# A change to a kernel

A Trainium2 kernel in Tile. Each change is traced through the code before it is run; then its result is given, and at the end why.

## The inputs

The reference program's inputs, by name, type and shape:

~~~text
L0_attn_x: float32 [2, 1024, 512]
L0_attn_Wq: float32 [512, 512]
L0_attn_bq: float32 [512]
L0_attn_Wk: float32 [128, 512]
L0_attn_bk: float32 [128]
L0_attn_Wv: float32 [128, 512]
L0_attn_bv: float32 [128]
L0_attn_Wo: float32 [512, 512]
L0_attn_bo: float32 [512]
L0_ffn_gate_w: float32 [1408, 512]
L0_ffn_up_w: float32 [1408, 512]
L0_ffn_down_w: float32 [512, 1408]
L0_ffn_gate_s: float32 [1408]
L0_ffn_up_s: float32 [1408]
L0_ffn_down_s: float32 [512]
~~~

## The kernel

This version passes the check below.

~~~python
import math
import concourse.bass as bass
import concourse.tile as tile
from concourse import mybir
from concourse.masks import make_identity
F32 = mybir.dt.float32
F32R = mybir.dt.float32r
AF = mybir.ActivationFunctionType
ALU = mybir.AluOpType
AX = mybir.AxisListType
PSUM = bass.MemoryType.PSUM
DRAM = bass.MemoryType.DRAM
P = 128
B, T, D = 2, 1024, 512
HQ, HKV, HD = 32, 8, 16
G = HQ // HKV
E = 32
INTER = 1408
NT = T // P
NC = D // P
NF = INTER // P
W = D + 2 * HKV * HD
QK = D + HKV * HD
KV = D + HKV * HD
HALF = 512
NH = T // HALF
TH = HALF // P
SCALE = 1.0 / math.sqrt(HD)
EPS = 1e-5
UNITS = [(b, qh, g) for b in range(B) for qh in range(NH) for g in range(HKV)]
US = NT
STEPS = len(UNITS) * US
QS = HKV * US
LEAD = 11
def attn_ffn_kernel(tc, x, wqkv, bqkv, wo, bo, rope, wg, wu, wd, gs, us, ds, out):
    nc = tc.nc
    def pool(name, bufs=1, **kw):
        return tc.alloc_tile_pool(name=name, bufs=bufs, **kw)
    base = pool("base")
    dram = pool("dram", space=DRAM)
    dram2 = pool("dram2", 2, space=DRAM)
    ap1 = pool("ap1")
    ap2 = pool("ap2", 2)
    ap3 = pool("ap3", 3)
    ap4 = pool("ap4", 4)
    wp = pool("wp", side="right")
    qp1 = pool("qp1", side="right")
    qp2 = pool("qp2", 2, side="right")
    qp4 = pool("qp4", 4, side="right")
    ps_q = pool("ps_q", 4, space=PSUM)
    ps_a0 = pool("ps_a0", 4, space=PSUM)
    psf = [(ps_q, "pf")]
    def bank(name, shape=(P, HALF)):
        p, tag = psf[0]
        return p.tile(list(shape), F32, tag=tag, name=name)
    ident = base.tile([P, P], F32, name="ident")
    make_identity(nc, ident)
    wqkv_sb = qp1.tile([P, NC, W], F32, name="wqkv_sb")
    bcol = qp1.tile([P, QK // P], F32, name="bcol")
    bv_sb = qp1.tile([P, W - KV], F32, name="bv_sb")
    rope_sb = qp1.tile([P, NT, 2, HD], F32, name="rope_sb")
    XS = {}
    def load_x(b, t):
        if b == 0:
            if t % TH == 0:
                XS["first"] = ap2.tile([P, TH, D], F32, tag="prob", name="xs0")
            XS[b, t] = XS["first"][:, t % TH, :]
        else:
            XS[b, t] = qp4.tile([P, D], F32, tag="xs", name="xs")
        nc.sync.dma_start(out=XS[b, t], in_=x[b, t * P : (t + 1) * P, :])
    def load_wqkv(n0, n1):
        nc.sync.dma_start(out=wqkv_sb[:, :, n0:n1], in_=wqkv[:, :, n0:n1])
    nc.sync.dma_start(out=rope_sb, in_=rope)
    for t in range(TH):
        load_x(0, t)
    for t in range(TH, NT):
        load_x(0, t)
    load_wqkv(D, KV)
    nc.sync.dma_start(out=bcol, in_=bqkv[:, 0:QK].rearrange("o (m p) -> p (o m)", p=P))
    load_wqkv(0, P)
    load_wqkv(KV, W)
    nc.sync.dma_start(out=bv_sb, in_=bqkv[:, KV:W].to_broadcast([P, W - KV]))
    load_wqkv(P, D)
    wo_sb = base.tile([P, NC, D], F32, name="wo_sb")
    bo_sb = base.tile([P, D], F32, name="bo_sb")
    dsb = base.tile([P, D], F32, name="dsb")
    gst = base.tile([P, NF], F32, name="gst")
    ust = base.tile([P, NF], F32, name="ust")
    gs2 = base.tile([P, NF], F32, name="gs2")
    mhalf = base.tile([P, 1], F32, name="mhalf")
    nc.gpsimd.memset(mhalf, -0.5)
    wg_sb = wp.tile([P, NC, INTER], F32, name="wg_sb")
    wu_sb = wp.tile([P, NC, INTER], F32, name="wu_sb")
    def load_weights():
        for c in range(NC):
            nc.sync.dma_start(out=wg_sb[:, c, :], in_=wg[:, c, :])
            nc.sync.dma_start(out=wu_sb[:, c, :], in_=wu[:, c, :])
        nc.sync.dma_start(out=wo_sb, in_=wo)
        nc.sync.dma_start(out=bo_sb, in_=bo.to_broadcast([P, D]))
        nc.sync.dma_start(out=dsb, in_=ds.to_broadcast([P, D]))
        nc.sync.dma_start(out=gst, in_=gs)
        nc.sync.dma_start(out=ust, in_=us)
        nc.gpsimd.tensor_scalar(gs2, gst, 0.5, None, ALU.mult)
    qT, kT = [], []
    for b in range(B):
        qT_b = dram.tile([NH, 2, 2 * D, HALF], F32, name=f"qT{b}")
        kT_b = dram.tile([2 * HKV * HD, T], F32, name=f"kT{b}")
        qT.append(qT_b)
        kT.append(kT_b)
    vas, mts = [], []
    for b in range(B):
        va = ap1.tile([P, NT, HKV, HD, 2], F32, name=f"va{b}")
        nc.gpsimd.memset(va, 1.0)
        vas.append(va)
    ones = ap1.tile([P, P], F32R, name="ones")
    nc.gpsimd.memset(ones.bitcast(F32), 1.0)
    for i in range(2):
        mt = ap1.tile([P, HALF], F32R, name=f"mt{i}")
        nc.gpsimd.memset(mt.bitcast(F32), 0.0)
        mts.append(mt)
    later = {}
    now = [0]
    def after(n, f):
        later.setdefault(now[0] + n, []).append(f)
    XT, QB = {}, {}
    swap = [(i ^ (HD // 2)) for i in range(E)]
    cosT = qp1.tile([P, T], F32, name="cosT")
    sinT = qp1.tile([P, T], F32, name="sinT")
    def rope_turn():
        rep = qp1.tile([P, NT * 2, P // HD, HD], F32, name="rep")
        nc.vector.tensor_copy(
            rep,
            rope_sb.rearrange("p t s d -> p (t s) d")
            .unsqueeze(2)
            .to_broadcast([P, NT * 2, P // HD, HD]),
        )
        for i, tab in enumerate((cosT, sinT)):
            for half in range(NH):
                pt = bank("pt")
                for t in range(TH):
                    row = rep[:, (half * TH + t) * 2 + i, :, :]
                    nc.tensor.transpose(
                        pt[:, t * P : (t + 1) * P],
                        row.rearrange("p h d -> p (h d)"),
                        ident,
                    )
                nc.scalar.copy(tab[:, half * HALF : (half + 1) * HALF], pt)
    def x_turn(b, t):
        half = t // TH
        if t % TH == 0:
            XT[b, half] = qp2.tile([P, NC, HALF], F32, tag="xT", name="xT")
        xs = XS.pop((b, t))
        pt = bank("pt", (P, NC, P))
        for c in range(NC):
            nc.tensor.transpose(pt[:, c, :], xs[:, c * P : (c + 1) * P], ident)
        to = XT[b, half][:, :, (t % TH) * P : (t % TH + 1) * P]
        if b == 0 and t % 2:
            nc.vector.tensor_copy(to, pt)
        else:
            nc.scalar.copy(to, pt)
    def qk_block(b, half, m, c0=0, c1=NC, fast=False):
        if c0 == 0:
            QB["p"] = bank("pq")
        pq = QB["p"]
        for c in range(c0, c1):
            nc.tensor.matmul(
                pq,
                wqkv_sb[:, c, m * P : (m + 1) * P],
                XT[b, half][:, c, :],
                start=c == 0,
                stop=c == NC - 1,
            )
        if c1 < NC:
            return
        ns = slice(half * HALF, (half + 1) * HALF)
        q = qp2.tile([P, HALF], F32, tag="q", name="q")
        rot = qp1.tile([P, HALF], F32, tag="rot", name="rot")
        t1 = qp1.tile([P, HALF], F32, tag="t1", name="t1")
        hi = qp2.tile([P, HALF], F32R, tag="hi", name="hi")
        lo = qp2.tile([P, HALF], F32R, tag="lo", name="lo")
        nc.scalar.activation(q, pq, AF.Identity, bias=bcol[:, m : m + 1])
        e = nc.vector if fast else nc.gpsimd
        nc.gpsimd.tensor_tensor(t1, q, cosT[:, ns], ALU.mult)
        def rest():
            nc.vector.stream_shuffle(rot, q, swap)
            e.tensor_tensor(rot, rot, sinT[:, ns], ALU.mult)
            e.tensor_tensor(t1, t1, rot, ALU.add)
            (nc.scalar.copy if fast else nc.gpsimd.tensor_copy)(hi, t1)
            e.tensor_tensor(lo, t1, hi.bitcast(F32), ALU.subtract)
        def store():
            for i, h in enumerate((hi, lo)):
                if m == D // P:
                    nc.sync.dma_start(
                        out=kT[b].rearrange("(p r) n -> p r n", r=2)[:, i, ns], in_=h.bitcast(F32)
                    )
                else:
                    nc.sync.dma_start(
                        out=qT[b][half, i, m * 2 * P : (m + 1) * 2 * P, :].rearrange(
                            "(p r) n -> p r n", r=2
                        ),
                        in_=h.bitcast(F32).unsqueeze(1).to_broadcast([P, 2, HALF]),
                    )
        if fast:
            rest()
            store()
        else:
            after(1, rest)
            after(3, store)
    def v_block(b, half):
        pv = bank("pv", (P, TH, HKV * HD))
        for t in range(TH):
            for c in range(NC):
                nc.tensor.matmul(
                    pv[:, t, :],
                    XT[b, half][:, c, t * P : (t + 1) * P],
                    wqkv_sb[:, c, KV:W],
                    start=c == 0,
                    stop=c == NC - 1,
                )
        nc.vector.tensor_tensor(
            vas[b][:, half * TH : (half + 1) * TH, :, :, 0],
            pv.rearrange("p t (g d) -> p t g d", d=HD),
            bv_sb.rearrange("p (g d) -> p g d", d=HD).unsqueeze(1).to_broadcast([P, TH, HKV, HD]),
            ALU.add,
        )
    KS, QH, QL, MX = {}, {}, {}, {}
    def prep(u):
        b, qh, g = UNITS[u]
        KS[u] = ap3.tile([P, T], F32R, tag="KS", name="KS")
        QH[u] = ap3.tile([P, HALF], F32R, tag="QH", name="QH")
        QL[u] = ap3.tile([P, HALF], F32R, tag="QL", name="QL")
        for j in range(G):
            nc.sync.dma_start(
                out=KS[u][j * E : (j + 1) * E, :].bitcast(F32), in_=kT[b][g * E : (g + 1) * E, :]
            )
        for i, op in enumerate((QH[u], QL[u])):
            nc.sync.dma_start(out=op.bitcast(F32), in_=qT[b][qh, i, g * P : (g + 1) * P, :])
    PA, PB = {}, {}
    def max_pass(n, j, i):
        u, s = divmod(n, US)
        t, half = divmod(s, NH)
        if u not in MX:
            MX[u] = ap2.tile([P, TH, G, NH], F32, tag="mx", name="mx")
        r = slice(j * E, (j + 1) * E)
        if i == 0:
            PA[j] = ps_a[0].tile([P, HALF], F32, tag="pa", name="pa")
        nc.tensor.matmul(
            PA[j],
            (QH, QL)[i][u][r, t * P : (t + 1) * P],
            KS[u][r, half * HALF : (half + 1) * HALF],
            start=i == 0,
            stop=i == 1,
        )
        if i == 1:
            nc.vector.tensor_reduce(MX[u][:, t, j, half : half + 1], PA.pop(j), AX.X, ALU.max)
    def max_rows(u):
        neg = ap2.tile([P, TH, G], F32, tag="neg", name="neg")
        nc.vector.tensor_reduce(neg, MX.pop(u), AX.X, ALU.max, negate=True)
        mm = ap2.tile([P, G, 2, TH], F32R, tag="mm", name="mm")
        hi, lo = (mm[:, :, i, :].rearrange("p j t -> p t j") for i in range(2))
        nc.vector.tensor_copy(hi, neg)
        nc.vector.tensor_tensor(lo, neg, hi.bitcast(F32), ALU.subtract)
        mr = ap2.tile([P, E], F32, tag="mr", name="mr")
        nc.vector.transpose(mr, mm.bitcast(F32).rearrange("p j i t -> p (j i t)"))
        md = dram2.tile([E, P], F32, tag="md", name="md")
        for k in range(P // E):
            nc.sync.dma_start(out=md[:, k * E : (k + 1) * E], in_=mr[k * E : (k + 1) * E, :])
        rows = md.rearrange("(j i t) n -> i j (t n)", j=G, i=2)
        for i in range(2):
            nc.sync.dma_start(out=mts[u % 2][i : P : E, :].bitcast(F32), in_=rows[i])
    def exp_pass(n, j, i, prob):
        u, kc = divmod(n, US)
        r = slice(j * E, (j + 1) * E)
        if i == 0:
            PB[j] = ps_b.tile([P, HALF], F32, tag="pb", name="pb")
        nc.tensor.matmul(
            PB[j],
            ones[r, :] if i == 2 else KS[u][r, kc * P : (kc + 1) * P],
            (QH[u], QL[u], mts[u % 2])[i][r, :],
            start=i == 0,
            stop=i == 2,
        )
        if i == 2:
            nc.scalar.activation(prob[:, j, :], PB.pop(j), AF.Exp, scale=SCALE)
    PV, NUM = {}, {}
    def av(n, prob):
        u, kc = divmod(n, US)
        b, qh, g = UNITS[u]
        if kc == 0:
            PV[u] = ps_v.tile([P, HALF], F32, tag="pv", name="pv")
        for j in range(G):
            nc.tensor.matmul(
                PV[u][j * E : (j + 1) * E, :],
                vas[b][:, kc, g, :, :].rearrange("p d o -> p (d o)"),
                prob[:, j, :],
                start=kc == 0,
                stop=kc == US - 1,
            )
        if kc == US - 1:
            unit_out(u)
    def unit_out(u):
        b, qh, g = UNITS[u]
        q = u // HKV
        o = ap1.tile([P, HALF], F32, tag="o", name="o")
        nc.scalar.copy(o, PV.pop(u))
        if g % 2 == 0:
            NUM[q, g // 2] = ap4.tile([P, HALF], F32, tag="num", name="num")
            NUM["den"] = ap1.tile([P, HALF], F32, tag="den", name="den")
        num, den = NUM[q, g // 2], NUM["den"]
        r0 = (g % 2) * G * HD
        rows = slice(r0, r0 + G * HD)
        nc.sync.dma_start(out=num[rows, :], in_=o[0:P:2, :])
        nc.sync.dma_start(out=den[rows, :], in_=o[1:P:2, :])
        if g % 2:
            for k in range(TH):
                ns = slice(k * P, (k + 1) * P)
                after(k + 1, lambda ns=ns: nc.vector.reciprocal(den[:, ns], den[:, ns]))
            after(TH + 1, lambda: nc.vector.tensor_tensor(num, num, den, ALU.mult))
    XQ, FP = {}, {}
    LASTQ = B * NH - 1
    def load_residual(q, t):
        b, qh = divmod(q, NH)
        XQ[q, t] = fp5.tile([P, D], F32, tag="xq", name="xq")
        r = qh * TH + t
        nc.sync.dma_start(out=XQ[q, t], in_=x[b, r * P : (r + 1) * P, :])
        nc.gpsimd.tensor_tensor(XQ[q, t], XQ[q, t], bo_sb, ALU.add)
    def sums(row):
        st = fp2.tile([P, 6], F32, tag="st", name="st")
        mv = fp2.tile([P, 2], F32, tag="mv", name="mv")
        nc.vector.bn_stats(st, row)
        nc.vector.bn_aggr(mv, st)
        rs = fp2.tile([P, 1], F32, tag="rs", name="rs")
        nc.gpsimd.tensor_scalar(rs, mv[:, 1:2], EPS, None, ALU.add)
        nc.gpsimd.tensor_tensor(rs, rs, mhalf, ALU.pow)
        return mv, rs
    def norm(row, e):
        mv, rs = sums(row)
        e.tensor_scalar(row, row, mv[:, 0:1], rs, ALU.subtract, ALU.mult)
    def project(q, t):
        py = bank("py")
        for c in range(NC):
            nc.tensor.matmul(
                py,
                NUM[q, c][:, t * P : (t + 1) * P],
                wo_sb[:, c, :],
                start=c == 0,
                stop=c == NC - 1,
            )
        if q == LASTQ:
            row = XQ[q, t]
            nc.vector.tensor_tensor(row, py, row, ALU.add)
            mv, rs = sums(row)
            after(
                1,
                lambda: nc.vector.tensor_scalar(
                    row, row, mv[:, 0:1], rs, ALU.subtract, ALU.mult
                ),
            )
            return
        ys = fp1.tile([P, D], F32, tag="ys", name="ys")
        nc.scalar.copy(ys, py)
        def rest():
            nc.vector.tensor_tensor(XQ[q, t], ys, XQ[q, t], ALU.add)
            norm(XQ[q, t], nc.gpsimd)
        after(1, rest)
    def x1_turn(q, t):
        if t == 0:
            FP["x1T"] = fp1.tile([P, NC, HALF], F32, tag="x1T", name="x1T")
        px = bank("px", (P, NC, P))
        for c in range(NC):
            nc.tensor.transpose(px[:, c, :], XQ[q, t][:, c * P : (c + 1) * P], ident)
        nc.scalar.copy(FP["x1T"][:, :, t * P : (t + 1) * P], px)
    def hidden(f, up, c0, c1):
        if c0 == 0:
            FP["p"] = bank("pg")
        p = FP["p"]
        for c in range(c0, c1):
            nc.tensor.matmul(
                p,
                (wu_sb if up else wg_sb)[:, c, f * P : (f + 1) * P],
                FP["x1T"][:, c, :],
                start=c == 0,
                stop=c == NC - 1,
            )
        if c1 < NC:
            return
        if not up:
            if f == 0:
                FP["h"] = fp1.tile([P, NF, HALF], F32, tag="h", name="h")
            th = fp1.tile([P, HALF], F32, tag="th", name="th")
            z = fp1.tile([P, HALF], F32, tag="z", name="z")
            nc.scalar.activation(th, p, AF.Tanh, scale=gs2[:, f : f + 1])
            nc.scalar.mul(z, p, gs2[:, f : f + 1])
            FP["z"] = z
            after(
                1, lambda: nc.vector.scalar_tensor_tensor(z, th, 1.0, z, ALU.add, ALU.mult)
            )
        else:
            pus = fp1.tile([P, HALF], F32, tag="pus", name="pus")
            nc.scalar.mul(pus, p, ust[:, f : f + 1])
            h, z = FP["h"], FP["z"]
            after(1, lambda: nc.gpsimd.tensor_tensor(h[:, f, :], pus, z, ALU.mult))
    def down(q, t, f0, f1):
        if f0 == 0:
            FP["d"] = bank("pd")
        pd = FP["d"]
        h = FP["h"]
        for f in range(f0, f1):
            nc.tensor.matmul(
                pd, h[:, f, t * P : (t + 1) * P], wd_sb[:, f, :], start=f == 0, stop=f == NF - 1
            )
        if f1 < NF:
            return
        ys = fp1.tile([P, D], F32, tag="ys", name="ys")
        if q == LASTQ:
            nc.vector.tensor_tensor(ys, pd, dsb, ALU.mult)
            nc.vector.tensor_tensor(XQ[q, t], ys, XQ[q, t], ALU.add)
            norm(XQ[q, t], nc.vector)
        else:
            nc.scalar.copy(ys, pd)
            nc.gpsimd.tensor_tensor(ys, ys, dsb, ALU.mult)
            nc.gpsimd.tensor_tensor(XQ[q, t], ys, XQ[q, t], ALU.add)
            after(1, lambda: norm(XQ[q, t], nc.gpsimd))
        def store():
            b, qh = divmod(q, NH)
            r = qh * TH + t
            nc.sync.dma_start(out=out[b, r * P : (r + 1) * P, :], in_=XQ.pop((q, t)))
            if q + 1 < B * NH and (q + 1, t) != (LASTQ, TH - 1):
                load_residual(q + 1, t)
        after(1 if q == LASTQ else 5, store)
    def in_two(*block):
        return [lambda c0=c0: qk_block(*block, c0, c0 + 2) for c0 in (0, 2)]
    fill = []
    for half, m in ((0, 2), (0, 3), (1, 0), (1, 1), (1, 2), (1, 3)):
        fill.extend(in_two(0, half, m))
    for half in range(NH):
        for t in range(half * TH, (half + 1) * TH):
            fill.append(lambda t=t: (x_turn(1, t), t + TH < NT and load_x(1, t + TH)))
        for m in (QK // P - 1, *range(QK // P - 1)):
            fill.extend(in_two(1, half, m))
        fill.append(lambda half=half: v_block(1, half))
    fill = [(0, f) for f in fill]
    def quarter(q):
        first = (q + 1) * QS + 6
        fs = [lambda t=t: project(q, t) for t in range(TH)]
        fs += [lambda t=t: x1_turn(q, t) for t in range(TH)]
        for f in range(NF):
            for up in (False, True):
                for c0 in (0, 2):
                    fs.append(lambda a=(f, up, c0, c0 + 2): hidden(*a))
        for t in range(TH):
            for f0, f1 in ((0, 4), (4, 8), (8, NF)):
                fs.append(lambda a=(q, t, f0, f1): down(*a))
        return [(first, f) for f in fs]
    order = tc.manual_schedule()
    order.__enter__()
    for t in range(TH):
        x_turn(0, t)
    rope_turn()
    for t in range(TH, NT):
        x_turn(0, t)
    qk_block(0, 0, D // P, fast=True)
    qk_block(0, 1, D // P, fast=True)
    qk_block(0, 0, 0, fast=True)
    for half in range(NH):
        v_block(0, half)
    prep(0)
    prep(1)
    ps_a = [ps_a0]
    for n in range(LEAD):
        now[0] = n - LEAD
        for a in "0a 1a 0b 1b 2a 3a 2b 3b".split():
            max_pass(n, int(a[0]), "ab".index(a[1]))
        for f in later.pop(now[0], ()):
            f()
        if n % US == US - 1:
            max_rows(n // US)
        if n == 2:
            qk_block(0, 0, 1)
        if n == 7:
            prep(2)
    for t in range(4):
        load_x(1, t)
    for p in (ps_a0, ps_q):
        p.release()
    ps_a[0] = pool("ps_a", 3, space=PSUM)
    ps_b = pool("ps_b", 4, space=PSUM)
    ps_v = pool("ps_v", 1, space=PSUM)
    psf[0] = (ps_a[0], "pa")
    load_weights()
    R1 = "B0a B1a A2a B3a B0b B1b A2b A3a B0c B1c B2a A3b".split()
    R2 = "A0a A1a B2b B3b A0b A1b B2c B3c".split()
    RB = "B0a B1a B2a B3a B0b B1b B2b B3b B0c B1c B2c B3c".split()
    def passes(n, order, prob):
        for s in order:
            j, i = int(s[1]), "abc".index(s[2])
            if s[0] == "B":
                exp_pass(n, j, i, prob)
            else:
                max_pass(n + LEAD, j, i)
    before = None
    for n in range(STEPS):
        now[0] = n
        prob = ap2.tile([P, G, HALF], F32, tag="prob", name="prob")
        both = n + LEAD < STEPS
        passes(n, R1 if both else RB, prob)
        for f in later.pop(n, ()):
            f()
        if fill and fill[0][0] <= n:
            fill.pop(0)[1]()
        if both:
            passes(n, R2, prob)
        if before is not None:
            av(*before)
        before = (n, prob)
        u, s = divmod(n, US)
        if s == US - 1 and u + 3 < len(UNITS):
            prep(u + 3)
        if (n + LEAD) % US == US - 1 and n + LEAD < STEPS:
            max_rows((n + LEAD) // US)
        if n == QS - 12:
            qp4.release()
            qp2.release()
            qp1.release()
            fp1 = pool("fp1", side="right")
            fp2 = pool("fp2", 2, side="right")
            fp5 = pool("fp5", 5, side="right")
            wd_sb = fp1.tile([P, NF, D], F32, name="wd_sb")
            nc.sync.dma_start(out=wd_sb, in_=wd)
            for t in range(TH):
                load_residual(0, t)
            for q in range(B * NH - 1):
                fill.extend(quarter(q))
    av(*before)
    for p in (ps_v, ps_b, ps_a[0]):
        p.release()
    ps_x = pool("ps_x", 8, space=PSUM)
    psf[0] = (ps_x, "px")
    rest = fill[-3:]
    del fill[-3:]
    last = quarter(LASTQ)
    n = STEPS
    while fill or later:
        now[0] = n
        for f in later.pop(n, ()):
            f()
        if fill:
            fill.pop(0)[1]()
        n += 1
    load_residual(LASTQ, TH - 1)
    fill = last[:TH] + rest + last[TH:]
    while fill or later:
        now[0] = n
        for f in later.pop(n, ()):
            f()
        if fill:
            fill.pop(0)[1]()
        n += 1
    order.__exit__(None, None, None)
    for p in (ps_x, fp5, fp2, fp1, wp, ap4, ap3, ap2, ap1, dram2, dram, base):
        p.release()
def _laid_out(i):
    import numpy as np
    def chunks(w):
        wt = np.asarray(w).T
        return np.ascontiguousarray(wt.reshape(-1, P, wt.shape[1]).transpose(1, 0, 2))
    qkv = [np.asarray(i[f"L0_attn_{k}"]) for k in ("Wq", "Wk", "Wv")]
    bias = [np.asarray(i[f"L0_attn_{k}"]) for k in ("bq", "bk", "bv")]
    inv = (1.0 / np.float32(10000.0) ** (np.arange(0, HD, 2, dtype=np.float32) / np.float32(HD))).astype(
        np.float32
    )
    ang = np.arange(T, dtype=np.float32)[:, None] * inv[None, :]
    cos, sin = np.cos(ang), np.sin(ang)
    rope = np.stack([np.concatenate([cos, cos], 1), np.concatenate([-sin, sin], 1)], 1)
    rope = rope.astype(np.float32).reshape(NT, P, 2, HD).transpose(1, 0, 2, 3)
    return {
        "x": np.asarray(i["L0_attn_x"]),
        "wqkv": chunks(np.concatenate(qkv, 0)),
        "bqkv": np.concatenate(bias)[None, :],
        "wo": chunks(i["L0_attn_Wo"]),
        "bo": np.asarray(i["L0_attn_bo"])[None, :],
        "rope": rope,
        "wg": chunks(i["L0_ffn_gate_w"]),
        "wu": chunks(i["L0_ffn_up_w"]),
        "wd": chunks(i["L0_ffn_down_w"]),
        "gs": np.asarray(i["L0_ffn_gate_s"]).reshape(NF, P).T,
        "us": np.asarray(i["L0_ffn_up_s"]).reshape(NF, P).T,
        "ds": np.asarray(i["L0_ffn_down_s"])[None, :],
    }
def kernel(**inputs):
    import numpy as np
    import concourse.bacc as bacc
    from concourse.bass_utils import run_bass_kernel_spmd
    nc = bacc.Bacc("TRN2", target_bir_lowering=False, num_devices=1)
    arrays, args = {}, []
    for name, a in _laid_out(inputs).items():
        a = np.ascontiguousarray(a)
        arrays[f"in_{name}_dram"] = a
        args.append(
            nc.dram_tensor(f"in_{name}_dram", a.shape, mybir.dt.from_np(a.dtype), kind="ExternalInput").ap()
        )
    args.append(nc.dram_tensor("out_0_dram", (B, T, D), F32, kind="ExternalOutput").ap())
    with tile.TileContext(nc) as tc:
        attn_ffn_kernel(tc, *args)
    r = run_bass_kernel_spmd(nc, [arrays], core_ids=[0])
    return r.results[0]["out_0_dram"]
~~~

## The check

Each version is built for the chip and then run in the instruction-level simulator with its race detector on. The run must end, and the outputs must be finite and agree with the reference within bounds. A version can fail by a data race, a semaphore race, a deadlock, NaN or inf, wrong values, a read of memory that it has not written, or a refusal by the build. The simulator fills memory that was never written with NaN and refuses most reads of bytes that still belong to an earlier tile. Tile gives a tile its slot at its first write; tiles of one tag take their slots in the order in which the code first writes them, while other ready work may be reordered; a deadlock over slots is found when the kernel is built.

## Change 1, to the kernel above

~~~diff
--- before.py
+++ after.py
@@ -31,7 +31,7 @@
 US = NT
 STEPS = len(UNITS) * US
 QS = HKV * US
-LEAD = 11
+LEAD = 12
 def attn_ffn_kernel(tc, x, wqkv, bqkv, wo, bo, rope, wg, wu, wd, gs, us, ds, out):
     nc = tc.nc
     def pool(name, bufs=1, **kw):
@@ -63,7 +63,7 @@
     def load_x(b, t):
         if b == 0:
             if t % TH == 0:
-                XS["first"] = ap2.tile([P, TH, D], F32, tag="prob", name="xs0")
+                XS["first"] = ap3.tile([P, TH, D], F32, tag="prob", name="xs0")
             XS[b, t] = XS["first"][:, t % TH, :]
         else:
             XS[b, t] = qp4.tile([P, D], F32, tag="xs", name="xs")
@@ -243,16 +243,16 @@
             MX[u] = ap2.tile([P, TH, G, NH], F32, tag="mx", name="mx")
         r = slice(j * E, (j + 1) * E)
         if i == 0:
-            PA[j] = ps_a[0].tile([P, HALF], F32, tag="pa", name="pa")
+            PA[n, j] = ps_a[0].tile([P, HALF], F32, tag="pa", name="pa")
         nc.tensor.matmul(
-            PA[j],
+            PA[n, j],
             (QH, QL)[i][u][r, t * P : (t + 1) * P],
             KS[u][r, half * HALF : (half + 1) * HALF],
             start=i == 0,
             stop=i == 1,
         )
         if i == 1:
-            nc.vector.tensor_reduce(MX[u][:, t, j, half : half + 1], PA.pop(j), AX.X, ALU.max)
+            nc.vector.tensor_reduce(MX[u][:, t, j, half : half + 1], PA.pop((n, j)), AX.X, ALU.max)
     def max_rows(u):
         neg = ap2.tile([P, TH, G], F32, tag="neg", name="neg")
         nc.vector.tensor_reduce(neg, MX.pop(u), AX.X, ALU.max, negate=True)
@@ -268,35 +268,39 @@
         rows = md.rearrange("(j i t) n -> i j (t n)", j=G, i=2)
         for i in range(2):
             nc.sync.dma_start(out=mts[u % 2][i : P : E, :].bitcast(F32), in_=rows[i])
-    def exp_pass(n, j, i, prob):
+    def exp_pass(n, j, i, prob, alone=False):
         u, kc = divmod(n, US)
         r = slice(j * E, (j + 1) * E)
         if i == 0:
-            PB[j] = ps_b.tile([P, HALF], F32, tag="pb", name="pb")
+            pa = alone and (j == G - 1) != (n % 2)
+            PB[n, j] = (ps_a[0] if pa else ps_b).tile(
+                [P, HALF], F32, tag="pa" if pa else "pb", name="pb"
+            )
         nc.tensor.matmul(
-            PB[j],
+            PB[n, j],
             ones[r, :] if i == 2 else KS[u][r, kc * P : (kc + 1) * P],
             (QH[u], QL[u], mts[u % 2])[i][r, :],
             start=i == 0,
             stop=i == 2,
         )
         if i == 2:
-            nc.scalar.activation(prob[:, j, :], PB.pop(j), AF.Exp, scale=SCALE)
-    PV, NUM = {}, {}
+            nc.scalar.activation(prob[:, j, :], PB.pop((n, j)), AF.Exp, scale=SCALE)
+    PV, PVN, NUM = {}, {}, {}
     def av(n, prob):
         u, kc = divmod(n, US)
         b, qh, g = UNITS[u]
-        if kc == 0:
+        done = PVN[u] = PVN.get(u, -1) + 1
+        if done == 0:
             PV[u] = ps_v.tile([P, HALF], F32, tag="pv", name="pv")
         for j in range(G):
             nc.tensor.matmul(
                 PV[u][j * E : (j + 1) * E, :],
                 vas[b][:, kc, g, :, :].rearrange("p d o -> p (d o)"),
                 prob[:, j, :],
-                start=kc == 0,
-                stop=kc == US - 1,
-            )
-        if kc == US - 1:
+                start=done == 0,
+                stop=done == US - 1,
+            )
+        if done == US - 1:
             unit_out(u)
     def unit_out(u):
         b, qh, g = UNITS[u]
@@ -314,8 +318,8 @@
         if g % 2:
             for k in range(TH):
                 ns = slice(k * P, (k + 1) * P)
-                after(k + 1, lambda ns=ns: nc.vector.reciprocal(den[:, ns], den[:, ns]))
-            after(TH + 1, lambda: nc.vector.tensor_tensor(num, num, den, ALU.mult))
+                after(min(k + 1, TH - 1), lambda ns=ns: nc.vector.reciprocal(den[:, ns], den[:, ns]))
+            after(TH, lambda: nc.vector.tensor_tensor(num, num, den, ALU.mult))
     XQ, FP = {}, {}
     LASTQ = B * NH - 1
     def load_residual(q, t):
@@ -387,7 +391,7 @@
         if not up:
             if f == 0:
                 FP["h"] = fp1.tile([P, NF, HALF], F32, tag="h", name="h")
-            th = fp1.tile([P, HALF], F32, tag="th", name="th")
+            th = FP["h"][:, f, :]
             z = fp1.tile([P, HALF], F32, tag="z", name="z")
             nc.scalar.activation(th, p, AF.Tanh, scale=gs2[:, f : f + 1])
             nc.scalar.mul(z, p, gs2[:, f : f + 1])
@@ -396,10 +400,9 @@
                 1, lambda: nc.vector.scalar_tensor_tensor(z, th, 1.0, z, ALU.add, ALU.mult)
             )
         else:
-            pus = fp1.tile([P, HALF], F32, tag="pus", name="pus")
-            nc.scalar.mul(pus, p, ust[:, f : f + 1])
-            h, z = FP["h"], FP["z"]
-            after(1, lambda: nc.gpsimd.tensor_tensor(h[:, f, :], pus, z, ALU.mult))
+            h, z = FP["h"][:, f, :], FP["z"]
+            nc.scalar.mul(h, p, ust[:, f : f + 1])
+            after(1, lambda: nc.gpsimd.tensor_tensor(h, h, z, ALU.mult))
     def down(q, t, f0, f1):
         if f0 == 0:
             FP["d"] = bank("pd")
@@ -428,28 +431,27 @@
             if q + 1 < B * NH and (q + 1, t) != (LASTQ, TH - 1):
                 load_residual(q + 1, t)
         after(1 if q == LASTQ else 5, store)
-    def in_two(*block):
-        return [lambda c0=c0: qk_block(*block, c0, c0 + 2) for c0 in (0, 2)]
-    fill = []
-    for half, m in ((0, 2), (0, 3), (1, 0), (1, 1), (1, 2), (1, 3)):
-        fill.extend(in_two(0, half, m))
+    fill = [lambda a=(0, half, m): qk_block(*a) for half, m in ((0, 2), (0, 3))]
+    fill += [lambda m=m: qk_block(0, 1, m) for m in range(QK // P - 1)]
+    def two_turns(t):
+        for i in (t, t + 1):
+            x_turn(1, i)
+            if i + TH < NT:
+                load_x(1, i + TH)
     for half in range(NH):
-        for t in range(half * TH, (half + 1) * TH):
-            fill.append(lambda t=t: (x_turn(1, t), t + TH < NT and load_x(1, t + TH)))
-        for m in (QK // P - 1, *range(QK // P - 1)):
-            fill.extend(in_two(1, half, m))
+        fill += [lambda t=half * TH + i: two_turns(t) for i in (0, 2)]
+        fill += [lambda a=(1, half, m): qk_block(*a) for m in (QK // P - 1, *range(QK // P - 1))]
         fill.append(lambda half=half: v_block(1, half))
     fill = [(0, f) for f in fill]
     def quarter(q):
-        first = (q + 1) * QS + 6
+        first = (q + 1) * QS // 2 + 3
         fs = [lambda t=t: project(q, t) for t in range(TH)]
-        fs += [lambda t=t: x1_turn(q, t) for t in range(TH)]
+        fs += [lambda t=t: (x1_turn(q, t), x1_turn(q, t + 1)) for t in (0, 2)]
         for f in range(NF):
             for up in (False, True):
-                for c0 in (0, 2):
-                    fs.append(lambda a=(f, up, c0, c0 + 2): hidden(*a))
+                fs.append(lambda a=(f, up, 0, NC): hidden(*a))
         for t in range(TH):
-            for f0, f1 in ((0, 4), (4, 8), (8, NF)):
+            for f0, f1 in ((0, 6), (6, NF)):
                 fs.append(lambda a=(q, t, f0, f1): down(*a))
         return [(first, f) for f in fs]
     order = tc.manual_schedule()
@@ -483,42 +485,53 @@
         load_x(1, t)
     for p in (ps_a0, ps_q):
         p.release()
-    ps_a[0] = pool("ps_a", 3, space=PSUM)
-    ps_b = pool("ps_b", 4, space=PSUM)
+    ps_a[0] = pool("ps_a", 4, space=PSUM)
+    ps_b = pool("ps_b", 3, space=PSUM)
     ps_v = pool("ps_v", 1, space=PSUM)
     psf[0] = (ps_a[0], "pa")
     load_weights()
-    R1 = "B0a B1a A2a B3a B0b B1b A2b A3a B0c B1c B2a A3b".split()
-    R2 = "A0a A1a B2b B3b A0b A1b B2c B3c".split()
-    RB = "B0a B1a B2a B3a B0b B1b B2b B3b B0c B1c B2c B3c".split()
-    def passes(n, order, prob):
-        for s in order:
-            j, i = int(s[1]), "abc".index(s[2])
-            if s[0] == "B":
-                exp_pass(n, j, i, prob)
-            else:
-                max_pass(n + LEAD, j, i)
-    before = None
-    for n in range(STEPS):
+    WITH_FILL = """F B2a0 B0a0 A3a1 A1a0 B2b0 B0b0 A3b1 A1b0 B2c0 B0c0 A3a0 B1a1 V0 B1b1 A3b0 A0a0
+        B2a1 B1c1 B3a0 A0a1 B2b1 A1a1 B3b0 B2c1 A0b1 A1b1 B3c0 V1 A2a0 A0b0 B1a0 B3a1 A2a1 B0a1 B3b1
+        B1b0 A2b0 B0b1 B1c0 B3c1 A2b1 B0c1""".split()
+    NO_FILL = """A1a1 A2a0 A1a0 A2b0 B3a0 A1b0 B3b0 B0a0 A1b1 B3c0 B0b0 A3a1 B0c0 V0 B1a0 A0a0 A3b1 B2a1
+        B1b0 A0a1 B3a1 B2b1 B1c0 A0b1 B3b1 B2c1 V1 B3c1 B1a1 A0b0 B2a0 B1b1 A3a0 A3b0 B1c1 B2b0 B2c0
+        A2a1 A2b1 B0a1 B0b1 B0c1""".split()
+    NO_A = """F B0a0 B1a0 B2a0 B3a0 B0b0 B1b0 B2b0 B3b0 B0c0 B1c0 B2c0 B3c0 V0 B0a1 B1a1 B2a1 B3a1 B0b1
+        B1b1 B2b1 B3b1 B0c1 B1c1 B2c1 B3c1 V1""".split()
+    def v_hook(n):
         now[0] = n
-        prob = ap2.tile([P, G, HALF], F32, tag="prob", name="prob")
-        both = n + LEAD < STEPS
-        passes(n, R1 if both else RB, prob)
         for f in later.pop(n, ()):
             f()
-        if fill and fill[0][0] <= n:
-            fill.pop(0)[1]()
-        if both:
-            passes(n, R2, prob)
-        if before is not None:
-            av(*before)
-        before = (n, prob)
-        u, s = divmod(n, US)
+    before = None
+    for c in range(STEPS // 2):
+        probs = {}
+        alone = 2 * c + LEAD >= STEPS
+        has_fill = bool(fill) and fill[0][0] <= c
+        for s in NO_A if alone else WITH_FILL if has_fill else NO_FILL:
+            if s == "F":
+                if has_fill:
+                    fill.pop(0)[1]()
+                continue
+            n = 2 * c + int(s[-1])
+            if s[0] == "V":
+                v_hook(n)
+                if before is not None:
+                    av(n - 2, before[n - 2])
+                continue
+            j, i = int(s[1]), "abc".index(s[2])
+            if s[0] == "A":
+                max_pass(n + LEAD, j, i)
+                continue
+            if i == 2 and n not in probs:
+                probs[n] = ap3.tile([P, G, HALF], F32, tag="prob", name="prob")
+            exp_pass(n, j, i, probs.get(n), alone)
+        before = probs
+        u, s = divmod(2 * c + 1, US)
         if s == US - 1 and u + 3 < len(UNITS):
             prep(u + 3)
-        if (n + LEAD) % US == US - 1 and n + LEAD < STEPS:
-            max_rows((n + LEAD) // US)
-        if n == QS - 12:
+        if (2 * c + 1 + LEAD) % US == US - 1 and not alone:
+            max_rows((2 * c + 1 + LEAD) // US)
+        if c == QS // 2 - 6:
             qp4.release()
             qp2.release()
             qp1.release()
@@ -531,15 +544,17 @@
                 load_residual(0, t)
             for q in range(B * NH - 1):
                 fill.extend(quarter(q))
-    av(*before)
+    for n, prob in sorted(before.items()):
+        v_hook(n + 2)
+        av(n, prob)
     for p in (ps_v, ps_b, ps_a[0]):
         p.release()
     ps_x = pool("ps_x", 8, space=PSUM)
     psf[0] = (ps_x, "px")
-    rest = fill[-3:]
-    del fill[-3:]
+    rest = fill[-2:]
+    del fill[-2:]
     last = quarter(LASTQ)
-    n = STEPS
+    n = STEPS + 2
     while fill or later:
         now[0] = n
         for f in later.pop(n, ()):
~~~

### Trace

1. Hunks in order.
- LEAD 11 → 12: prologue length and the offset of `max_pass`.
- `xs0` and `prob` move to ap3 (3 slots of 8 KiB).
- PA and PB are keyed by (n, j); `exp_pass` can take its bank from tag pa; `av` counts with PVN.
- Reciprocals come at +1, +2, +3, +3, and the multiply at +4.
- `th` and `pus` become `h[:, f, :]`.
- Fills merge: whole `qk_block`, two turns, whole `hidden`, `down` in two parts. The gate is `(q + 1) * QS // 2 + 3`.
- ps_a has 4 banks, ps_b 3, ps_v 1. The main loop makes 128 trips of two steps, one F per trip.
- Drain: `rest = fill[-2:]`, n starts at STEPS + 2.

2. LEAD. The prologue covers n = 0..11, with `max_rows(0)` at 7. Trip c covers max steps 2c+12 and 2c+13, which share a unit because 2c is even. `max_rows` runs where 2c % 8 == 2: unit 1 at c=1, unit 18 at 2c=138 (c=69). Unit 18's exps start at n=144, c=72. `prep(2)` at n=7 follows the store of m=1, made at now=-10 with `after(3, store)` and run at n=5. That is in time.

3. Are the PSUM banks enough? In WITH_FILL at most three pa tiles are open (A0 of step 0, A0 and A1 of step 1); `pd` held between two F's makes four of 4. Its pb peak is B1a0, B3a1, B0a1: three of 3. NO_FILL peaks at A1a1, A2a0, A1a0 (three) and B1a0, B2a1, B3a1 (three). NO_A uses pb for j=0..2 and pa for j=3 on even n, and three pa plus one pb on odd n, plus `pd`: four pa. Every a/b/c string is complete and in order in the three lists. Total 4+3+1 = 8 banks.

4. Prob slots. Trip c holds probs 2c-2 and 2c-1 and opens a third at the first c pass of step 0. V0 consumes 2c-2 before step 1's first c pass (B1c1, B2c1 or B0c1), so three slots suffice. `av` goes in n order, so `done` equals kc: start at 0, stop at 7.

5. SBUF in bytes per partition, with small tiles rounded up to 32. base 13024, ap1 25088, ap2 896, ap3 24576+24576, ap4 8192: 96352. wp 45056. The qp pools are 34336+28672+8192 = 71200. Sum 212608 against about 212,800; about 200 remain. The later fp pools take 57344+192+10240 = 67776, less than qp. It fits, narrowly; the Trainium skill (SBUF page) gives about 208 KiB as usable.

6. `th` in h: tanh writes h[:, f], the `scalar_tensor_tensor` at V0 of that trip reads it, and the next trip's F overwrites it with `nc.scalar.mul(h, p, ...)`. Program order and Tile's WAR tracking keep this right. All operands are fp32 SBUF on VectorE, ScalarE or GpSimd; PSUM is read by ScalarE only.

7. First quarter. Unit 7's last step is n=63, so its `av` runs at V1 of c=32 (now=65). The multiply is at 69, V1 of c=34. The gate is 35, so `project(0, 0)` at c=35 follows it. The early fills number 2+4+2·(2+5+1) = 22, done by c=21; the pools are released at c=26, after the last store.

8. How many F's does a quarter take? 4 projects, 2 turn pairs, 11·2 = 22 hidden, 4·2 = 8 down: 36. A quarter of the attention has QS/2 = 32 trips. The former list had 4+4+44+12 = 64 fills for 64 steps, so it held level; this one falls 4 trips behind per quarter. Quarter 0 takes c=35..70, so quarter 1 starts at c=71 although its gate is 67, and `project(1, 3)` runs at F of c=74. Quarter 2 starts at 107.

9. Does the lag matter to `NUM`? `NUM[q, g // 2] = ap4.tile(..., tag="num")` has 4 slots, all used by a quarter. Every project reads all four, so none is free until project(q, 3). For q=0: unit 8 ends at n=71, its `unit_out` is at V1 of c=36, and `project(0, 3)` is at c=38. The DMA into NUM[1, 0] waits those trips on the sync queue. Nothing PE needs up to c=38 is behind it: the `max_rows` of c=37 serves unit 10, first used at c=40. That case closes.

10. For q=1: unit 16 ends at n=135, and `unit_out(16)` is at V1 of c=68. Its `nc.sync.dma_start(out=num[rows, :], ...)` needs a slot freed only after `project(1, 3)`, F of c=74. Behind it on nc.sync come the `max_rows(18)` DMAs of c=69: md, then `mts[0]`. Unit 18's third pass, `(QH[u], QL[u], mts[u % 2])[i]`, is issued on PE at c=72, ahead of c=74. So PE waits for mts, mts sits behind the num DMA, and that DMA waits for a later PE instruction. With each engine's stream in written order, this is a cycle.

11. Could reordering open it? If ready DMAs pass the blocked one, mts arrives. Then the single `o` tile of unit 16 stays held by its waiting DMA; unit 17's `nc.scalar.copy(o, PV.pop(u))` at V1 of c=72 waits, and with it the single pv bank and unit 18's `av` at c=73, written before c=74. Only PE work also leaping over this would reach the project. `tc.manual_schedule()` suggests written order is kept; its code is not printed.

12. A second path of the same kind: `load_residual(1, 2)`, issued in the store at key 140 (V0 of c=70), is also behind the num DMA. VectorE's add for `project(1, 2)` at V0 of c=73 needs it, and the max reductions that free pa banks come after on VectorE. At q=2 the lag grows: unit 24's output is at c=100, `project(2, 3)` at c=110.

13. Drain: 36·3 − (128−35) = 15 fills remain; two become `rest`, both parts of `down(2, 3)`, and keys run on from STEPS+2 without a gap. Consistent.

14. Weighing: banks, probs, space and arithmetic close. The remaining fault is a slot cycle on tag num from 36 fills in 32 trips, first at NUM[2, 0]. It is certain if engine streams keep written order and avoidable only by wide reordering on both SP and PE. The likely outcome is a deadlock, probably found in the build.

Verdict before the run: it deadlocks (chance of passing: 27 in 100).

### Result

The version deadlocked.

~~~text
DeadlockException: Deadlock detected!
Tile num_7544 (needed by I-7546, InstDMACopy from kernel.py::316) is waiting for a slot of tag 'num' (without tag= or offset=, a tile's tag is its name) of pool 'ap4' (bufs=4); all of that tag's slots are held by num_4346, num_5157, num_5942, num_6727.
Tile mv_7924 (needed by I-7926, InstBNStatsAggregate from kernel.py::335) is waiting for a slot of tag 'mv' (without tag= or offset=, a tile's tag is its name) of pool 'fp2' (bufs=2); all of that tag's slots are held by mv_7715, mv_7813.
If the tiles on a line above must be live at the same time, raise bufs= for their tag or give some of them another tag.
  line 618, in kernel: with tile.TileContext(nc) as tc:
~~~

## Trying a fix

Steps 8 and 10 found it: 36 fills per 32 trips. `num_7544`, wanted at line 316, is likely `NUM[2, 0]`; the four named holders await `project(1, 3)`. The `mv_7924` line likely follows from step 12's blocked `load_residual`. Whole `down` calls give 32 fills, and `rest` becomes one.

~~~diff
--- before.py
+++ after.py
@@ -452,6 +452,5 @@
                 fs.append(lambda a=(f, up, 0, NC): hidden(*a))
         for t in range(TH):
-            for f0, f1 in ((0, 6), (6, NF)):
-                fs.append(lambda a=(q, t, f0, f1): down(*a))
+            fs.append(lambda a=(q, t, 0, NF): down(*a))
         return [(first, f) for f in fs]
     order = tc.manual_schedule()
@@ -552,6 +551,6 @@
     ps_x = pool("ps_x", 8, space=PSUM)
     psf[0] = (ps_x, "px")
-    rest = fill[-2:]
-    del fill[-2:]
+    rest = fill[-1:]
+    del fill[-1:]
     last = quarter(LASTQ)
     n = STEPS + 2
~~~

Quarters start at c=35, 67 and 99. `project(1, 3)` falls at c=70 and `project(2, 3)` at c=102, before units 18 and 26 need their maxima. The last residual loads come at V0 of c=68 and c=100, just ahead of the waiting num DMA at V1. Three fills remain for the drain, one becoming `rest`. No space is added. The tight order of load and DMA, or a later fault hidden so far, is the main risk. Chance of passing: 86 in 100.

The patched version passed the check.

The run confirms that with 32 fills per quarter the wait on tag `num` no longer ends in a deadlock and that a one-entry `rest` keeps the drain complete; it was not run on a chip, and neither hunk was tested alone. The patch cures the fault for the check. It gives up the change's two-part `down`: all 11 matmuls now run at one F. A fifth `num` slot would take 2048 bytes where about 200 remain.

## Why change 1 failed

The rule comes from the message: a tile waits until a slot of its tag is free, and `project(q, 3)` is the last to read all four. Before the change 64 fills met 64 steps, so quarter 1 started on its gate, step 134; `unit_out(16)` came at step 136 and `project(1, 3)` at step 137. The wait was short, and nothing that project's matmuls needed was queued behind it.

On a chip. The build stops while the instructions are being ordered, so no program exists and nothing reaches a chip.

The trace in hindsight. Steps 8 and 10 decided it, and they hold. The message's first line fits them.

The `mts[0]` wait of step 10 is real in written order, but the message does not name it. The second line fits step 12's path through `load_residual(1, 2)`, likely met sooner: at the GpSimd add of c=70 and an mv tile of c=72, before the c=73 add named there. The mv slots were not traced.

Step 11 rested on unprinted scheduler code; the result settles that no reordering opened the cycle. In the patched version `NUM[2, 0]` still waits, from V1 of c=68 to `project(1, 3)` at c=70. This is the pattern that step 9 found harmless for quarter 0. `load_residual(1, 3)` comes at V0 of c=68, ahead of the waiting DMA, and unit 17's output comes only at c=72, so the paths of steps 11 and 12 are gone.

To carry over. When a change regroups filler work into fewer trips, count fills against trips per period, then compare the trip of the last reader of each fully used tag with the trip of its next first write, and follow what queues behind a blocked DMA.
